# A change to a kernel

A Trainium2 kernel in Tile for eight cores. Each change is traced through the code before it is run; then its result is given, and at the end why.

## The inputs

From the reference program:

~~~python
kernel_name = 'mk_cond_resid_d2_seqx_r2_6e4bb0'
_drawn_inputs = setup_float32
def setup_float32(seed: int=0):
    np.random.seed(seed)
    _w = jnp.asarray
    def _rec_inputs():
        import jax
        import jax.numpy as jnp
        _rk = jax.random.key(0)
        x = -1.528e-05 + 0.9999 * jax.random.normal(jax.random.fold_in(_rk, 1), (128, 128, 512), jnp.float32)
        _lenS = 128 - jax.random.randint(jax.random.fold_in(_rk, 7), (128,), 0, max(1, 128 // 4) + 1, jnp.int32)
        _lenS2 = 128 - jax.random.randint(jax.random.fold_in(_rk, 8), (128,), 0, max(1, 128 // 4) + 1, jnp.int32)
        cond_1024 = -0.00608245 + 1.00131 * jax.random.normal(jax.random.fold_in(_rk, 11), (128, 512), jnp.float32)
        return (x, cond_1024)
    x, cond_1024 = _rec_inputs()
    def _L0_cond_setup():
        import jax, jax.numpy as jnp
        import numpy as np
        LATENT = 512
        key = jax.random.key(0)
        k1, k2, k3, k4 = jax.random.split(key, 4)
        B, T, D = (64, 256, LATENT)
        h_t = jax.random.normal(k1, (B, D), dtype=jnp.float32)
        z = jax.random.normal(k2, (B, T, D), dtype=jnp.float32)
        bound = 1.0 / np.sqrt(2 * D)
        W = jax.random.uniform(k3, (D, 2 * D), minval=-bound, maxval=bound, dtype=jnp.float32)
        b = jax.random.uniform(k4, (D,), minval=-bound, maxval=bound, dtype=jnp.float32)
        alpha = jnp.full((D,), 0.1, dtype=jnp.float32)
        return {'h_t': h_t, 'z': z, 'W': W, 'b': b, 'alpha': alpha}
    _L0_cond_all = _L0_cond_setup()
    _L0_cond_in = {k: v for k, v in _L0_cond_all.items() if k in ('W', 'b', 'alpha')}
    del _L0_cond_all
    def _L1_cond_setup():
        import jax, jax.numpy as jnp
        import numpy as np
        N, T, D, H = (64, 256, 512, 512)
        key = jax.random.key(0)
        k1, k2, k3, k4 = jax.random.split(key, 4)
        x = jax.random.normal(k1, (N, T, D), dtype=jnp.float32)
        h0 = jax.random.normal(k2, (N, H), dtype=jnp.float32)
        Wx = jax.random.normal(k3, (D, H), dtype=jnp.float32) / jnp.sqrt(jnp.float32(D))
        Wh = jax.random.normal(k4, (H, H), dtype=jnp.float32) / jnp.sqrt(jnp.float32(H))
        b = jnp.zeros((H,), dtype=jnp.float32)
        return {'x': x, 'h0': h0, 'Wx': Wx, 'Wh': Wh, 'b': b}
    _L1_cond_all = _L1_cond_setup()
    _L1_cond_in = {k: v for k, v in _L1_cond_all.items() if k in ('Wx', 'Wh', 'b')}
    del _L1_cond_all
    return {'x': x, 'cond_1024': cond_1024, 'L0_cond_W': _L0_cond_in['W'], 'L0_cond_b': _L0_cond_in['b'], 'L0_cond_alpha': _L0_cond_in['alpha'], 'L1_cond_Wx': _L1_cond_in['Wx'], 'L1_cond_Wh': _L1_cond_in['Wh'], 'L1_cond_b': _L1_cond_in['b']}
def setup_float32(seed=0):
    import zlib
    import numpy as np
    out = dict(_drawn_inputs(seed))
    spreads = {'L0_cond_alpha': (0.10000000149011612, 0.6), 'L1_cond_b': (0.0, 0.1)}
    factors = {'L0_cond_b': 26.719}
    for name, (base, spread) in spreads.items():
        noise = np.random.default_rng([zlib.crc32(name.encode()), seed]).standard_normal(out[name].shape)
        drawn = base * np.exp(spread * noise) if base else spread * noise
        out[name] = jnp.asarray(drawn.astype(out[name].dtype))
    for name, factor in factors.items():
        out[name] = (out[name] * factor).astype(out[name].dtype)
    return out
def setup_inputs():
    return {k: jnp.asarray(v).astype(jnp.bfloat16) for k, v in setup_float32(0).items()}
~~~

## The kernel

This version passes the check below.

~~~python
from concourse import bass, mybir
F32 = mybir.dt.float32
BF = mybir.dt.bfloat16
ACTF = mybir.ActivationFunctionType
ALU = mybir.AluOpType
ENG = mybir.EngineType
T = 128
NB = 16
D = 512
B = 16
LAG = 5
def input_shard_spec():
    return {
        "x": (("core_a", "core_b", "hbm"), None, None),
        "cond_1024": (("core_a", "core_b", "hbm"), None),
    }
def kernel(tc, ins, outs):
    nc = tc.nc
    out = outs[0]
    x = ins["x"]
    pe, act, dve, pool, sp = nc.tensor, nc.scalar, nc.vector, nc.gpsimd, nc.sync
    pid = nc.sync.partition_id()
    is0 = pid == 0
    from contextlib import ExitStack
    es = ExitStack()
    with es:
        cst = es.enter_context(tc.tile_pool(name="cst", bufs=1))
        recvp = es.enter_context(tc.tile_pool(name="recvp", bufs=1))
        ring = es.enter_context(tc.tile_pool(name="ring", bufs=1))
        psum = es.enter_context(tc.tile_pool(name="psum", bufs=1, space=bass.MemoryType.PSUM))
        ident = cst.tile([128, 128], BF, name="ident")
        wT = cst.tile([128, 8, 512], BF, name="wT")
        wx = cst.tile([128, 4, 512], BF, name="wx")
        wh = cst.tile([128, 4, 512], BF, name="wh")
        wnat = [cst.tile([128, 1024], BF, name=f"wnat{o}") for o in range(4)]
        zeros = cst.tile([128, 512], BF, name="zeros")
        condn = cst.tile([16, 512], BF, name="condn")
        small = cst.tile([12, 128], BF, name="small")
        cols = cst.tile([128, 12], F32, name="cols")
        leak = cst.tile([128, 4, 16], F32, name="leak")
        b1rep = cst.tile([128, 2, 4, 16], BF, name="b1rep")
        b0rep = cst.tile([128, 4, 8, 16], BF, name="b0rep")
        warm = cst.tile([128, 8], F32, name="warm")
        hinit = cst.tile([128, 4, 16], BF, name="hinit")
        GRP = ((0, 1), (1, 3), (3, 4))
        sg = [cst.tile([128, 16 * (b - a), 2], F32, name=f"sg{a}") for a, b in GRP]
        recv = [recvp.tile([128, 8, 512], BF, name=f"recv{j}") for j in range(NB)]
        def ptile(shape, dt, tag, bufs=1):
            return psum.tile(shape, dt, name=tag, tag=tag, bufs=bufs)
        def rtile(shape, dt, tag, bufs):
            return ring.tile(shape, dt, name=tag, tag=tag, bufs=bufs)
        u1 = ptile([128, 4, 8, 1, 16], F32, "u1")
        u2 = [ptile([128, 8, 2, 16], F32, f"u2{r}") for r in range(2)]
        u3 = ptile([128, 4, 8, 1, 16], F32, "u3")
        def u_blk(g, j):
            if g == 1:
                return u2[j % 2]
            return (u1, u2, u3)[g][:, j % 4]
        def u_m(m, j):
            g, mm = ((0, 0), (1, 0), (1, 1), (2, 0))[m]
            return u_blk(g, j)[:, :, mm, :]
        xs_t = {}
        def load_x(j, eng=None):
            t = rtile([128, 512], BF, "xs", 4)
            (eng or sp).dma_start(out=t[:], in_=x[:, 8 * j:8 * j + 8, :].rearrange("b t d -> t b d"))
            xs_t[j] = t
        w_t, xT_t, ZL_t, H0_t, X1_t, H1_t, YT_t, Y_t = ({} for _ in range(8))
        tt = ptile([128, 2, 4, 128], BF, "tt")
        def in_transpose(j, c):
            if c == 0:
                xT_t[j] = rtile([128, 4, 8, 16], BF, "xT", 4)
            pe.transpose(tt[:, 0, c, :], xs_t[j][:, 128 * c:128 * c + 128], ident[:])
        def in_evac(j, c, n=1):
            dve.tensor_copy(xT_t[j][:, c:c + n].rearrange("p c t b -> p c (t b)"), tt[:, 0, c:c + n, :])
        def zfill(j, c):
            if c == 0:
                ZL_t[j] = rtile([128, 8, 4, 16, 2], F32, "ZL", 3)
            pool.tensor_copy(ZL_t[j][:, :, c, :, 0], xT_t[j][:, c, :, :])
        def ubias(j, m, eng=None):
            (dve.tensor_copy if eng is None else eng.copy)(u_m(m, j), b0rep[:, m])
        def proj0(j, m, k):
            pe.matmul(u_m(m, j), wT[:, 4 + k, 128 * m:128 * m + 128], xT_t[j][:, k],
                      start=False, stop=False, skip_group_check=True)
        def wbias(q, h):
            if h == 0 and q not in w_t:
                w_t[q] = ptile([128, 4, 4, 16], F32, "w", 2)
            s = slice(2 * h, 2 * h + 2)
            dve.tensor_copy(w_t[q][:, s], b1rep[:])
        def proj1(q, m, k):
            j, h = divmod(q, 2)
            pe.matmul(w_t[q][:, :, m, :], wx[:, k, 128 * m:128 * m + 128],
                      X1_t[j][:, k, 4 * h:4 * h + 4, :],
                      start=False, stop=False, skip_group_check=True)
        def h0_prev(t, k):
            if t == 0:
                return hinit[:, k, :]
            j, i = divmod(t - 1, 8)
            return H0_t[j][:, k, i, :]
        def h1_prev(t, k):
            if t == 0:
                return hinit[:, k, :]
            j, i = divmod(t - 1, 8)
            return H1_t[j][:, k, i, :]
        def hl(t):
            j, i = divmod(t, 8)
            src = hinit[:] if t == 0 else H0_t[(t - 1) // 8][:, :, (t - 1) % 8, :]
            dve.tensor_tensor(ZL_t[j][:, i, :, :, 1], src, leak[:], ALU.mult)
        def mm0(t, k, m):
            j, i = divmod(t, 8)
            pe.matmul(u_m(m, j)[:, i, :], wT[:, k, 128 * m:128 * m + 128], h0_prev(t, k),
                      start=False, stop=False, skip_group_check=True)
        PH1 = [(0, 0), (0, 1), (0, 2), (0, 3)]
        PH2 = [(1, 0), (2, 0), (1, 1), (2, 1)]
        PH3 = [(3, 0), (3, 1), (1, 2), (2, 2), (3, 2), (1, 3), (2, 3), (3, 3)]
        v3 = None
        def l0_sig(t):
            j, i = divmod(t, 8)
            for g, (a, b) in enumerate(GRP):
                act.activation(sg[g][:, :, 1], u_blk(g, j)[:, i].rearrange("p c b -> p (c b)"), ACTF.Sigmoid)
        def l0_scan(t, vt):
            j, i = divmod(t, 8)
            for g, (a, b) in enumerate(GRP):
                dve.tensor_tensor_scan(vt[g][:].rearrange("p n w -> p (n w)"),
                                       sg[g][:].rearrange("p n w -> p (n w)"),
                                       ZL_t[j][:, i, a:b].rearrange("p c b w -> p (c b w)"),
                                       0.0, ALU.mult, ALU.add)
        def l0_tanh(t, vt):
            j, i = divmod(t, 8)
            if i == 0:
                H0_t[j] = rtile([128, 4, 8, 16], BF, "H0", 3)
            for g, (a, b) in enumerate(GRP):
                act.activation(H0_t[j][:, a:b, i, :], vt[g][:, :, 1].rearrange("p (c b) -> p c b", c=b - a), ACTF.Tanh)
        def x1add(a, b):
            j, i = divmod(a, 8)
            if i == 0:
                X1_t[j] = rtile([128, 4, 8, 16], BF, "X1", 4)
            s = slice(i, i + b - a)
            pool.tensor_tensor(X1_t[j][:, :, s, :], xT_t[j][:, :, s, :], H0_t[j][:, :, s, :], ALU.add)
        def mm1(t, m, k):
            q, i = divmod(t, 4)
            pe.matmul(w_t[q][:, i, m, :], wh[:, k, 128 * m:128 * m + 128], h1_prev(t, k),
                      start=False, stop=False, skip_group_check=True)
        def l1_act(t):
            q, i = divmod(t, 4)
            j, i8 = divmod(t, 8)
            if i8 == 0:
                H1_t[j] = rtile([128, 4, 8, 16], BF, "H1", 3)
            act.activation(H1_t[j][:, :, i8, :], w_t[q][:, i, :, :], ACTF.Tanh)
        def ysum(a, b):
            j, i = divmod(a, 8)
            if i == 0:
                YT_t[j] = rtile([128, 4, 8, 16], BF, "YT", 3)
            s = slice(i, i + b - a)
            pool.tensor_tensor(YT_t[j][:, :, s, :], X1_t[j][:, :, s, :], H1_t[j][:, :, s, :], ALU.add)
        def out_pe(j, c):
            if c == 0:
                Y_t[j] = rtile([128, 512], BF, "Y", 3)
            pe.transpose(tt[:, 1, c, :], YT_t[j][:, c].rearrange("p t b -> p (t b)"), ident[:])
        def out_evac(j, c):
            dve.tensor_copy(Y_t[j][:, 128 * c:128 * c + 128], tt[:, 1, c, :])
        cc = es.enter_context(tc.collective(replica_groups=[list(range(8))], shared_outs=[r[:] for r in recv], sems=NB))
        def send(j):
            inc = cc.remote_dma_broadcast_einops(recv[j][:], Y_t[j][:], remote_sem=cc.sems[j], repeat="R p f -> S p R f")
            cc.wait_inc(cc.sems[j], inc, acquire=[recv[j][:]])
        def store(j):
            for r in range(8):
                sp.dma_start(out=out[16 * r:16 * r + 16, 8 * j:8 * j + 8, :].rearrange("b t d -> t b d"),
                             in_=recv[j][:, r, :], cond=is0)
        def zero_bank(tile, n=1, w=512):
            for _ in range(n):
                pe.matmul(tile, zeros[:, 0:128], zeros[:, 0:w], start=True, stop=False, skip_group_check=True)
        W = ins["L0_cond_W"]
        with tc.manual_schedule(engines={ENG.PE, ENG.Activation, ENG.DVE, ENG.Pool}):
            sp.dma_start(out=wnat[0][:], in_=W[0:128, :])
            act.dma_start(out=wnat[1][:], in_=W[128:256, :])
            load_x(0)
            act.dma_start(out=wnat[2][:], in_=W[256:384, :])
            sp.dma_start(out=small[0:4, :], in_=ins["L0_cond_b"][:].rearrange("(c p) -> c p", c=4))
            act.dma_start(out=condn[:], in_=ins["cond_1024"][:, :])
            sp.dma_start(out=wnat[3][:], in_=W[384:512, :])
            dve.memset(zeros[:], 0.0)
            dve.memset(ident[:], 1.0)
            pool.affine_select(out=ident[:], in_=ident[:], pattern=[[-1, 128]], compare_op=ALU.is_equal,
                               fill=0.0, base=0, channel_multiplier=1)
            act.activation(warm[:], zeros[:, 0:8], ACTF.Sigmoid)
            sp.dma_start(out=small[4:8, :], in_=ins["L0_cond_alpha"][:].rearrange("(c p) -> c p", c=4))
            sp.dma_start(out=small[8:12, :], in_=ins["L1_cond_b"][:].rearrange("(c p) -> c p", c=4))
            load_x(1)
            sp.dma_start(out=wx[:], in_=ins["L1_cond_Wx"][:, :].rearrange("(k p) o -> p k o", p=128))
            load_x(2)
            sp.dma_start(out=wh[:], in_=ins["L1_cond_Wh"][:, :].rearrange("(k p) o -> p k o", p=128))
            for g in range(3):
                dve.memset(sg[g][:], 0.0)
            for u in (u1, u3):
                zero_bank(u[:].rearrange("p r t c b -> p (r t c b)"), 2)
            for u in u2:
                zero_bank(u[:].rearrange("p t c b -> p (t c b)"), 1, 256)
            ptag = ["w", "w", "v3"]
            def wtr(o, hf):
                n = 2 * o + 1 - hf
                tag = ptag[n % 3]
                pt = ptile([128, 2, 4, 128], BF, tag, 2 if tag == "w" else 1)
                for kk in range(4):
                    pe.transpose(pt[:, 0, kk, :], wnat[o][:, 128 * (4 * hf + kk):128 * (4 * hf + kk) + 128], ident[:])
                (dve.tensor_copy if hf else act.copy)(wT[:, 4 * hf:4 * hf + 4, 128 * o:128 * o + 128], pt[:, 0])
            def pr(m):
                for k in range(4):
                    proj0(0, m, k)
            wtr(0, 1)
            wtr(0, 0)
            wtr(1, 1)
            for c in range(4):
                in_transpose(0, c)
            in_evac(0, 0, 4)
            for c in range(4):
                zfill(0, c)
            wtr(1, 0)
            pc = tt[:].rearrange("p a c n -> p a (c n)")
            for c in range(4):
                pe.transpose(pc[:, 1, 16 * c:16 * c + 16], condn[:, 128 * c:128 * c + 128], ident[:16, :16])
            pe.transpose(pc[:, 1, 64:76], small[:], ident[:12, :12])
            dve.tensor_copy(hinit[:].rearrange("p c b -> p (c b)"), pc[:, 1, 0:64])
            dve.tensor_copy(cols[:], pc[:, 1, 64:76])
            dve.tensor_copy(b0rep[:].rearrange("p m t b -> p m (t b)"), cols[:, 0:4].unsqueeze(2).to_broadcast([128, 4, 128]))
            for m in range(4):
                ubias(0, m, act)
            dve.tensor_scalar(leak[:], cols[:, 4:8].unsqueeze(2).to_broadcast([128, 4, 16]), -1.0, 1.0, ALU.mult, ALU.add)
            wtr(2, 1)
            wtr(2, 0)
            pr(0)
            pr(1)
            hl(0)
            wtr(3, 1)
            wtr(3, 0)
            pr(2)
            pr(3)
            dve.tensor_copy(b1rep[:], cols[:, 8:12].unsqueeze(1).unsqueeze(3).to_broadcast([128, 2, 4, 16]))
            for q in (0, 1):
                w_t[q] = ptile([128, 4, 4, 16], F32, "w", 2)
                zero_bank(w_t[q][:].rearrange("p t m b -> p (t m b)"), 1, 256)
            dz_f32 = u1[:].rearrange("p r t c b -> p (r t c b)")[:, 384:512]
            for t in range(T + 24):
                j, i = divmod(t, 8)
                i4 = t % 4
                if i == 0 and j + 3 < NB:
                    load_x(j + 3)
                if i4 == 3 and t < T:
                    x1add(t - 3, t)
                late = [(0, 3)] if i == 7 else []
                ev = []
                if t < T:
                    for km in PH1:
                        if km not in late:
                            mm0(t, *km)
                c = i // 2
                if t < 2:
                    for cc_ in (2 * t, 2 * t + 1):
                        in_transpose(1, cc_)
                    ev.append(lambda t=t: in_evac(1, 2 * t, 2))
                elif j == 0 and i in (2, 3, 4, 5):
                    in_transpose(2, i - 2)
                    ev.append(lambda i=i: in_evac(2, i - 2))
                elif j > 0 and i % 2 == 0 and j + 2 < NB:
                    in_transpose(j + 2, c)
                    ev.append(lambda j=j, c=c: in_evac(j + 2, c))
                if i % 2 == 1 and j >= 2 and j - 2 < NB:
                    out_pe(j - 2, c)
                    ev.append(lambda j=j, c=c: out_evac(j - 2, c))
                if i4 in (2, 3):
                    q = t // 4
                    if q < T // 4:
                        ev.append(lambda q=q, h=i4 - 2: wbias(q, h))
                if t < T:
                    for km in PH2 + PH3 + late:
                        mm0(t, *km)
                    v3 = ptile([128, 16, 2], F32, "v3")
                    vt = [rtile([128, 16, 2], F32, "v1", 1), rtile([128, 32, 2], F32, "v2", 1), v3]
                    l0_sig(t)
                    if j + 1 < NB and i in (1, 2, 5):
                        ubias(j + 1, (1, 2, 5).index(i), act)
                    l0_scan(t, vt)
                    l0_tanh(t, vt)
                    if j + 1 < NB and i == 6:
                        ubias(j + 1, 3, act)
                    if ev:
                        ev.pop(0)()
                    if t + 1 < T:
                        hl(t + 1)
                for e in ev:
                    e()
                if t > 0 and i4 == 0 and t <= T:
                    x1add(t - 1, t)
                la, lb = [], []
                s = t - LAG
                if 0 <= s < T:
                    la = [lambda m=m, k=k: mm1(s, m, k) for m in range(4) for k in range(4)]
                if i4 in (0, 1):
                    q = t // 4 - 1
                    if 0 <= q < T // 4:
                        lb = [lambda m=m, k=k: proj1(q, m, k) for m in (2 * i4, 2 * i4 + 1) for k in range(4)]
                elif j + 1 < NB:
                    m = (2, 3, 6, 7).index(i)
                    lb = [lambda k=k: proj0(j + 1, m, k) for k in range(4)]
                if t < 17:
                    need = 1216 - 256 - 16 * len(la) - (64 if i4 in (0, 1) else 128) * len(lb)
                    need -= 256 if t < 2 else 128 if (t < 6 or t % 2 == 0) else 0
                    while need > 0:
                        n = min(need, 128)
                        lb.append(lambda n=n: pe.matmul(dz_f32[:, 0:n], zeros[:, 0:128], zeros[:, 0:n], start=False, stop=False,
                                                        skip_group_check=True))
                        need -= n
                head = 6 if i4 == 0 else 0
                for f in la[:head]:
                    f()
                la = la[head:]
                na, nb = len(la), len(lb)
                ia = 0
                for ib in range(nb):
                    upto = (ib * na) // nb
                    for f in la[ia:upto]:
                        f()
                    ia = max(ia, upto)
                    lb[ib]()
                for f in la[ia:]:
                    f()
                if 0 <= s < T:
                    l1_act(s)
                if j + 1 < NB and i4 in (0, 2):
                    zfill(j + 1, i // 2)
                q = t // 4 - 2
                if 0 <= q < T // 4 and i4 in (1, 3):
                    a = 4 * q + (0 if i4 == 1 else 2)
                    ysum(a, a + 2)
                if i == 7 and j >= 2 and j - 2 < NB:
                    send(j - 2)
                    store(j - 2)
~~~

## The check

Each version is built for the chip and then run in the instruction-level simulator with its race detector on. The run must end, and the outputs must be finite and agree with the reference within bounds. A version can fail by a data race, a semaphore race, a deadlock, NaN or inf, wrong values, a read of memory that it has not written, or a refusal by the build. The simulator fills memory that was never written with NaN and refuses most reads of bytes that still belong to an earlier tile. Tile gives a tile its slot at its first write; tiles of one tag take their slots in the order in which the code first writes them, while other ready work may be reordered; a deadlock over slots is found when the kernel is built.

## Change 1, to the kernel above

~~~diff
--- before.py
+++ after.py
@@ -52,6 +52,7 @@
         u1 = ptile([128, 4, 8, 1, 16], F32, "u1")
         u2 = [ptile([128, 8, 2, 16], F32, f"u2{r}") for r in range(2)]
         u3 = ptile([128, 4, 8, 1, 16], F32, "u3")
+        wbank = [ptile([128, 2, 4, 4, 16], F32, f"w{r}") for r in range(2)]
         def u_blk(g, j):
             if g == 1:
                 return u2[j % 2]
@@ -64,7 +65,7 @@
             t = rtile([128, 512], BF, "xs", 4)
             (eng or sp).dma_start(out=t[:], in_=x[:, 8 * j:8 * j + 8, :].rearrange("b t d -> t b d"))
             xs_t[j] = t
-        w_t, xT_t, ZL_t, H0_t, X1_t, H1_t, YT_t, Y_t = ({} for _ in range(8))
+        wf_t, w_t, xT_t, ZL_t, H0_t, X1_t, H1_t, YT_t, Y_t = ({} for _ in range(9))
         tt = ptile([128, 2, 4, 128], BF, "tt")
         def in_transpose(j, c):
             if c == 0:
@@ -83,7 +84,8 @@
                       start=False, stop=False, skip_group_check=True)
         def wbias(q, h):
             if h == 0 and q not in w_t:
-                w_t[q] = ptile([128, 4, 4, 16], F32, "w", 2)
+                wf_t[q] = wf_t[q % 2]
+                w_t[q] = wf_t[q][:, 0]
             s = slice(2 * h, 2 * h + 2)
             dve.tensor_copy(w_t[q][:, s], b1rep[:])
         def proj1(q, m, k):
@@ -195,11 +197,11 @@
                 zero_bank(u[:].rearrange("p r t c b -> p (r t c b)"), 2)
             for u in u2:
                 zero_bank(u[:].rearrange("p t c b -> p (t c b)"), 1, 256)
-            ptag = ["w", "w", "v3"]
             def wtr(o, hf):
                 n = 2 * o + 1 - hf
-                tag = ptag[n % 3]
-                pt = ptile([128, 2, 4, 128], BF, tag, 2 if tag == "w" else 1)
+                pt = ptile([128, 2, 4, 128], BF, "v3") if n % 3 == 2 else \
+                    wbank[n % 3][:].bitcast(BF).rearrange("p a t m b -> p (a t m b)").rearrange(
+                        "p (a c n) -> p a c n", a=2, c=4)
                 for kk in range(4):
                     pe.transpose(pt[:, 0, kk, :], wnat[o][:, 128 * (4 * hf + kk):128 * (4 * hf + kk) + 128], ident[:])
                 (dve.tensor_copy if hf else act.copy)(wT[:, 4 * hf:4 * hf + 4, 128 * o:128 * o + 128], pt[:, 0])
@@ -236,9 +238,9 @@
             pr(3)
             dve.tensor_copy(b1rep[:], cols[:, 8:12].unsqueeze(1).unsqueeze(3).to_broadcast([128, 2, 4, 16]))
             for q in (0, 1):
-                w_t[q] = ptile([128, 4, 4, 16], F32, "w", 2)
-                zero_bank(w_t[q][:].rearrange("p t m b -> p (t m b)"), 1, 256)
-            dz_f32 = u1[:].rearrange("p r t c b -> p (r t c b)")[:, 384:512]
+                wf_t[q] = wbank[q]
+                w_t[q] = wf_t[q][:, 0]
+                zero_bank(wf_t[q][:].rearrange("p a t m b -> p (a t m b)"))
             for t in range(T + 24):
                 j, i = divmod(t, 8)
                 i4 = t % 4
@@ -304,12 +306,13 @@
                 if t < 17:
                     need = 1216 - 256 - 16 * len(la) - (64 if i4 in (0, 1) else 128) * len(lb)
                     need -= 256 if t < 2 else 128 if (t < 6 or t % 2 == 0) else 0
+                    dz = wf_t[1 if t < LAG else (t - LAG) // 4][:, 1].rearrange("p t m b -> p (t m b)")
                     while need > 0:
                         n = min(need, 128)
-                        lb.append(lambda n=n: pe.matmul(dz_f32[:, 0:n], zeros[:, 0:128], zeros[:, 0:n], start=False, stop=False,
+                        lb.append(lambda n=n, dz=dz: pe.matmul(dz[:, 0:n], zeros[:, 0:128], zeros[:, 0:n], start=False, stop=False,
                                                         skip_group_check=True))
                         need -= n
-                head = 6 if i4 == 0 else 0
+                head = 6 if i4 == 0 else 9 if i == 2 else 13 if i == 7 else 0
                 for f in la[:head]:
                     f()
                 la = la[head:]
~~~

### Trace

**Step 1. The hunks in order.**
- `wbank`: two F32 PSUM tiles `[128, 2, 4, 4, 16]` under tags `w0` and `w1`, one buffer each.
- The dictionary line: a new dictionary `wf_t`, and `range(8)` becomes `range(9)`.
- `wbias`: no new tile under tag `w`. `wf_t[q] = wf_t[q % 2]`, and `w_t[q]` is half 0 of it.
- `wtr`: `ptag` goes; transposes with `n % 3` of 0 or 1 land in a BF view of `wbank`, and the third case stays on tag `v3`.
- Before the loop: `w_t[0..1]` are halves of `wbank`, `zero_bank` now covers 512 columns, and `dz_f32` in `u1` is removed.
- In the loop: the filler matmuls go to half 1 of a `wbank`, and `head` gains the values 9 and 13.

**Step 2. Do the tiles still fit PSUM?** Before: `u1` is 4·8·16·4 = 2048 B, one bank. `u2` is two tiles of 1024 B, each padded to a bank. `u3` is one bank, `tt` is 2·4·128·2 = 2048 B, one bank, tag `w` is two banks and `v3` is one. That makes eight. After: tag `w` is never allocated again, since both `ptile(..., "w", 2)` calls and the `wtr` use are gone. `w0` and `w1` are 2·4·4·16·4 = 2048 B each. The total is again eight banks of the eight that exist.

**Step 3. Names.** The tuple lists `wf_t, w_t, xT_t, ZL_t, H0_t, X1_t, H1_t, YT_t, Y_t`, which is nine names for nine dictionaries. `ptile` is defined before `wbank`. Tags `w0`, `w1` clash with none of `wnat0`, `wx`, `wh`. `ptag` and `dz_f32` have no remaining reader in the printed code.

**Step 4. Is the view in `wtr` well formed?** The F32 shape `[128, 2, 4, 4, 16]` becomes BF `[128, 2, 4, 4, 32]` by `bitcast(BF)`. Flattened it is 1024 per partition, and `"p (a c n) -> p a c n", a=2, c=4` gives n = 128. `pt[:, 0, kk, :]` is 128 contiguous BF columns, starting at byte 256·kk. The transpose output keeps the input dtype, BF. The Trainium skill's PSUM page says a 2-byte transpose writes pairs into aligned words, correct for unit step with runs of even length from a 4-byte boundary; 128 at 256·kk meets that. The evacuation reads `pt[:, 0]`, exactly the 512 BF columns just written, into a `[128, 4, 512]`-indexed slice of `wT` of shape `[128, 4, 128]`. The shapes agree.

**Step 5. Reuse of the banks across `wtr`.** By hand: (0,1) n=0 → `w0`; (0,0) n=1 → `w1`; (1,1) n=2 → `v3`; (1,0) n=3 → `w0`; (2,1) n=4 → `w1`; (2,0) n=5 → `v3`; (3,1) n=6 → `w0`; (3,0) n=7 → `w1`. Can the n=3 transposes overwrite n=0 before its copy has read it? There is no slot release between them now, because it is one long-lived tile. The ordering becomes a write-after-read on the same tensor, which Tile derives from its access history. The n=0 copy is issued earlier in program order, so PE waits for DVE and no cycle arises. `v3` keeps its rotation through one slot.

**Step 6. Written bits for the accumulations.** The BF transposes clear bits in the bank. After n=6 and n=7, `zero_bank(wf_t[q][:].rearrange("p a t m b -> p (a t m b)"))` runs with its defaults, n=1 and w=512: output `[128, 512]`, `zeros[:, 0:512]` moving, `start=True`. That is one whole bank on all partitions, leaving zeros and set bits in both halves. Every later matmul there has `start=False`, so no bit is cleared again. DVE writes do not alter bits. `wbias` therefore seeds values that `proj1` and `mm1` add to. Half 1 is also initialised before any filler accumulates on it.

**Step 7. Does a group overwrite a live one?** `wbias(q)` runs at t = 4q+2 and 4q+3; `proj1(q)` at 4q+4 and 4q+5; `mm1`/`l1_act` for steps 4q..4q+3 at t = 4q+5..4q+8.
- First: q=0 seeds bank 0 at t=2,3, is projected at t=4,5, and is read at t=5..8.
- The next user of bank 0, q=2, seeds at t=10,11, after the last read at t=8.
- Middle: q=10 is read to t=48 and q=12 seeds at t=50.
- Last: q=31 seeds at t=126,127 and is read at t=129..132.

For q ≥ 2, `wf_t[q % 2]` is `wf_t[0]` or `wf_t[1]`, set before the loop. The emission order is sound, and tracked dependencies enforce it across PE, ACT and DVE.

**Step 8. The filler.** `wf_t[1 if t < LAG else (t - LAG) // 4]`: t=0..4 gives index 1; t=5..8 gives 0; t=9..12 gives 1; t=13..16 gives 2. Is `wf_t[2]` present at t=13? `wbias(2, 0)` runs from `ev` at t=10, so it is. `[:, 1]` has 4·4·16 = 256 columns and n ≤ 128, so the access stays in half 1. The lambda binds `dz=dz`. The product is zero added to zero, and nobody reads half 1.

**Step 9. Bank conflicts from the filler.** At t=7, fillers write bank 0 half 1 on PE while `l1_act(2)` reads half 0 on ACT, and `wbias(1, 1)` writes bank 1 on DVE. The PSUM page says disjoint columns of one bank still collide, so column separation protects nothing. Both halves belong to one tile, though, and Tile serializes any same-bank pair of two engines within a tensor. At t=7 the fillers come before `l1_act(2)` in program order and after `l1_act(1)`, whose result `mm1(2)` awaits anyway. At t=10, `wbias(2, 0)` writes bank 0 while fillers are on bank 1. For t < 5 the fillers sit on bank 1, whose first seed is at t=6. PE against PE is full-height matmuls in queue order, with no row tiles.

**Step 10. The new `head` values.** At i=2 nine `mm1` calls, and at i=7 thirteen, precede the `lb` work. There `lb` is `proj0(j + 1, ...)` plus fillers, on other accumulators. `proj1` for the group of s is not displaced: at t=7, s=2 is in q=0, projected at t=4,5. Slicing an empty `la` at t=2 is harmless. Each `mm1` still runs once, before `l1_act(s)`. What it awaits, `l1_act(s - 1)`, was emitted in trip t-1, so no engine waits on something queued behind it.

**Step 11. Loss of the fillers in `u1`.** They only added zeros to columns 384:512, and the bits there come from `zero_bank` twice. `ubias` and `proj0` for j=3 do not depend on them.

**Step 12. Weighing.** No fault was found. The riskiest new access is the filler into half 1 of the bank that ACT reads and DVE seeds; one `wbank` tile covering both halves closes it, with the 512-column `zero_bank` supplying bits and data. Some doubt remains over dependency tracking through the `bitcast` view, whose implementation is not printed. The forecast is that this version passes.

Verdict before the run: it passes the check (chance of passing: 88 in 100).

### Result

The version passed the check.

## Why change 1 passed

A near version read memory that it had not written, or went out of bounds:

~~~text
concourse.bass_interp.WorkerFailure: Worker process crashed during simulation: 1 (exit code 1), 2 (exit code 1), 3 (exit code 1), 4 (exit code 1), 5 (exit code 1), 6 (exit code 1), 7 (exit code 1), 8 (exit code 1)
Worker 1 raised RuntimeError: Attempt to read data for psum tensor w_809 (id: 27) accessed memory that's potentially conflicting with
- w_273 (line 49, id: 14)
(The other workers' errors are in this exception's `raised`, and on stderr.)
~~~

From that version to this one:

~~~diff
--- before.py
+++ after.py
@@ -53,4 +53,5 @@
         u2 = [ptile([128, 8, 2, 16], F32, f"u2{r}") for r in range(2)]
         u3 = ptile([128, 4, 8, 1, 16], F32, "u3")
+        wbank = [ptile([128, 2, 4, 4, 16], F32, f"w{r}") for r in range(2)]
         def u_blk(g, j):
             if g == 1:
@@ -84,5 +85,5 @@
         def wbias(q, h):
             if h == 0 and q not in w_t:
-                wf_t[q] = ptile([128, 2, 4, 4, 16], F32, "w", 2)
+                wf_t[q] = wf_t[q % 2]
                 w_t[q] = wf_t[q][:, 0]
             s = slice(2 * h, 2 * h + 2)
@@ -197,9 +198,9 @@
             for u in u2:
                 zero_bank(u[:].rearrange("p t c b -> p (t c b)"), 1, 256)
-            ptag = ["w", "w", "v3"]
             def wtr(o, hf):
                 n = 2 * o + 1 - hf
-                tag = ptag[n % 3]
-                pt = ptile([128, 2, 4, 128], BF, tag, 2 if tag == "w" else 1)
+                pt = ptile([128, 2, 4, 128], BF, "v3") if n % 3 == 2 else \
+                    wbank[n % 3][:].bitcast(BF).rearrange("p a t m b -> p (a t m b)").rearrange(
+                        "p (a c n) -> p a c n", a=2, c=4)
                 for kk in range(4):
                     pe.transpose(pt[:, 0, kk, :], wnat[o][:, 128 * (4 * hf + kk):128 * (4 * hf + kk) + 128], ident[:])
@@ -238,5 +239,5 @@
             dve.tensor_copy(b1rep[:], cols[:, 8:12].unsqueeze(1).unsqueeze(3).to_broadcast([128, 2, 4, 16]))
             for q in (0, 1):
-                wf_t[q] = ptile([128, 2, 4, 4, 16], F32, "w", 2)
+                wf_t[q] = wbank[q]
                 w_t[q] = wf_t[q][:, 0]
                 zero_bank(wf_t[q][:].rearrange("p a t m b -> p (a t m b)"))
~~~

The easiest place to break is the filler into half 1 of a bank whose half 0 carries live sums. `wbias` and `proj1` write only half 0, and a filler has `start=False`, so it reads the old bytes to add to them. At t=13 `(t - LAG) // 4` becomes 2, and `need` is 1216 − 256 − 256 − 512 = 192, so fillers run on `wf_t[2]`.

In the near version `wf_t[q] = ptile([128, 2, 4, 4, 16], F32, "w", 2)` made that a new tile in a recycled slot. Its half 1 had no write under its own name; those bytes still belonged to the slot's earlier tile. The message reports a read for `w_809` of memory potentially conflicting with `w_273`, and names neither the instruction nor q. Its ids agree with q=2 and q=0: number the near version's PSUM tiles from 1 in code order (`u1`, two `u2`, `u3`, `tt`, eight in `wtr`) and q=0 is 14, q=1 is 15, the `v3` tiles of t=0..10 are 16 to 26, and q=2, made by `wbias(2, 0)` at t=10, is 27. Half 0 of that tile is fully seeded at t=10 and 11, before `proj1` at t=12, so the filler is the only access that reads bytes the tile has not written.

Here `wf_t[q] = wf_t[q % 2]` returns the lasting `wbank[0]`, whose half 1 was written by `zero_bank(wf_t[q][:].rearrange("p a t m b -> p (a t m b)"))`, 512 columns with `start=True`. The deciding rule, that bytes of an earlier tile may not be read, comes from the check and the message. The passing kernel before this change sent fillers to `u1`, and `wbias` covered all of its `w` tile before `proj1`.

The trace in hindsight. The forecast was right. Steps 6 and 8 decided it together: the 512-column `zero_bank` writes both halves, and `wf_t[2]` exists from t=10, before the filler at t=13. Recounted, the banks, the `wtr` rotation, the seed and read trips and the filler indices all hold. Step 8 settled that the name exists; only with step 6 does it settle that the bytes were written. The pass settles, for the simulator, step 12's open doubt about dependency tracking through `bitcast`. It does not settle bank collisions on a chip (not run).

To carry over. When accumulating filler matmuls are moved into a spare part of a PSUM tile, check that this part was written under the same tile: a tile newly taken from a rotating tag does not inherit its predecessor's zeroing.
